# A change to a kernel

A Trainium2 kernel in raw Bass. Each change is traced through the code before it is run; then its result is given, and at the end why.

## The inputs

From the reference program:

~~~python
kernel_name = 'mk_xattn_seq_d1_seqx_r2_d9de99'
~~~

The reference program's inputs, by name, type and shape:

~~~text
x: float32 [16, 512, 1024]
ctx_2048: float32 [16, 512, 1024]
L0_xattn_theta_w: float32 [256, 512]
L0_xattn_theta_b: float32 [256]
L0_xattn_phi_w: float32 [256, 512]
L0_xattn_phi_b: float32 [256]
L0_xattn_g_w: float32 [256, 512]
L0_xattn_g_b: float32 [256]
L0_xattn_w_w: float32 [512, 256]
L0_xattn_w_b: float32 [512]
L0_xattn_bn_gamma: float32 [512]
L0_xattn_bn_beta: float32 [512]
L0_xattn_bn_mean: float32 [512]
L0_xattn_bn_var: float32 [512]
~~~

## The kernel

This version passes the check below. Lines that stand in the diff are not repeated here, as marked.

~~~python
from contextlib import ExitStack
import concourse.bass as bass
from concourse import mybir
F32 = mybir.dt.float32
F32R = mybir.dt.float32r
BF16 = mybir.dt.bfloat16
ALU = mybir.AluOpType
ACT = mybir.ActivationFunctionType
P = 128
EPS = 1e-5
def xattn_kernel(nc, x, ctx_in, theta_w, theta_b, phi_w, phi_b, g_w, g_b, w_w, w_b,
                 bn_gamma, bn_beta, bn_mean, bn_var, out):
    B, C, N = x.shape
    CI = theta_w.shape[0]
    KC = C // P
    KI = CI // P
    HALF = 512
    NH = N // HALF
    CH = N // P
    QT = 4
# ... lines 21 to 42 stand in the diff
        def sem(name):
            return ctx.enter_context(nc.semaphore(name))
        x_sb = [sb(f"x_sb{p}", [P, KC, N]) for p in range(2)]
        ctx_sb = sb("ctx_sb", [P, NK, QN])
        ctxT = sb("ctxT", [P, RING, C])
        ctxT_hi = sb("ctxT_hi", [P, CH, C], F32R)
        ctxT_lo = sb("ctxT_lo", [P, CH, C], F32R)
        x_hi = sb("x_hi", [P, KC, N], F32R)
        x_lo = sb("x_lo", [P, KC, N], F32R)
        th_hi = sb("th_hi", [P, KI, N], F32R)
        th_lo = sb("th_lo", [P, KI, N], F32R)
        gram_hi = sb("gram_hi", [P, UPPER], F32R)
        gram_lo = sb("gram_lo", [P, UPPER], F32R)
# ... lines 56 to 63 stand in the diff
        wt_lo = sb("wt_lo", [P, KC, CI], F32R)
        wp_hi = sb("wp_hi", [P, KC, CI], F32R)
        wp_lo = sb("wp_lo", [P, KC, CI], F32R)
        z_hi = sb("z_hi", [P, KC, C], F32R)
        z_lo = sb("z_lo", [P, KC, C], F32R)
        phi_nat = sb("phi_nat", [P, KI, C])
        zb_row = sb("zb_row", [P, C])
        bp_row = sb("bp_row", [P, CI])
        ctx_sum = sb("ctx_sum", [P, C])
# ... lines 73 to 78 stand in the diff
        p1_raw = sb("p1_raw", [P, KI])
        p1 = sb("p1", [P, KI])
        vec_rows = sb("vec_rows", [5 * KC + 3 * KI, P])
        vec_cols = sb("vec_cols", [P, 5 * KC + 3 * KI])
        bt_col, bp_col, bg_col = (vec_cols[:, 5 * KC + i * KI:5 * KC + (i + 1) * KI] for i in range(3))
        nbp_col = sb("nbp_col", [P, KI])
# ... lines 85 to 90 stand in the diff
        wsT = x_sb[1][:, 3, :].rearrange("p (k o) -> p k o", k=KI)
        theta_nat = stage[:, 0:KI * C].rearrange("p (k c) -> p k c", k=KI)
# ... lines 93 to 106 stand in the diff
        wide_done = sem("wide_done")
        zb_done, zb_taken = sem("zb_done"), sem("zb_taken")
        split_hi = sem("split_hi")
        ctxT_made = sem("ctxT_made")
        ctxT_hi_made = sem("ctxT_hi_made")
        ctxT_lo_made = sem("ctxT_lo_made")
        ctxT_used = sem("ctxT_used")
        sum_split = sem("sum_split")
# ... lines 115 to 136 stand in the diff
                body(2 * t, t, 0, True, True)
                body(2 * t + 1, t, 1, True, True)
            body(B - 2, B // 2 - 1, 0, True, False)
            body(B - 1, B // 2 - 1, 1, False, False)
        block = ctx.enter_context(nc.Block())
        @block.sync
        def _(sp):
            def load_ctx(b):
                src = ctx_in[b].rearrange("(k q) (a n) -> a q k n", q=32, a=QT)
                for a in range(QT):
                    sp.dma_start(ctx_sb[32 * a:32 * a + 32, :, :], src[a]).then_inc(in_ctx, 16)
            def load_x(b, par):
                sp.dma_start(x_sb[par][:, :, :], x[b].rearrange("(m p) n -> p m n", p=P)).then_inc(in_x[par], 16)
            sp.dma_start(w_nat, w_w.rearrange("(m p) c -> p m c", p=P)).then_inc(in_w1, 16)
            row = 0
            for v in (w_b, bn_gamma, bn_beta, bn_mean, bn_var, theta_b, phi_b, g_b):
                rows = v.shape[0] // P
                sp.dma_start(vec_rows[row:row + rows, :], v.rearrange("(m p) -> m p", p=P)).then_inc(in_vec, 16)
                row += rows
            sp.dma_start(g_nat, g_w.rearrange("(k p) c -> p k c", p=P)).then_inc(in_w2, 16)
            load_ctx(0)
            sp.dma_start(phi_nat[:, :, :], phi_w.rearrange("(k p) c -> p k c", p=P)).then_inc(in_w3, 16)
            sp.dma_start(theta_nat, theta_w.rearrange("(k p) c -> p k c", p=P)).then_inc(in_w4, 16)
            sp.dma_start(bp_row[:, :], phi_b.partition_broadcast(P)).then_inc(in_bp, 16)
            load_x(0, 0)
            sp.wait_ge(ctxT_made, CH)
            load_ctx(1)
            sp.wait_ge(work_done, SETUP_GROUPS - 4)
            sp.wait_ge(zb_done, 1)
            load_x(1, 1)
            def body(b, half, par, nxt, nxt2):
                if nxt2:
# ... lines 169 to 175 stand in the diff
                    load_x(b + 2, par)
            batches(sp, body)
            sp.wait_ge(stored, 16 * KC * B)
        @block.gpsimd
        def _(pool):
            nc.gpsimd.memset(ident[:, :], 0.0).then_inc(ident_done, 1)
            pool.wait_ge(ident_done, 1)
            nc.gpsimd.affine_select(out=ident[:, :], in_=ident[:, :], compare_op=ALU.not_equal, fill=1.0, base=0,
                                    pattern=[[-1, P]], channel_multiplier=1).then_inc(ident_done, 1)
            nc.gpsimd.memset(ones_r[:, :].bitcast(F32), 1.0).then_inc(ones_done, 1)
            def prep_ctx(b, first=False):
                for c in range(CH):
                    src = ctxT[:, c % RING, :]
                    if first:
                        pool.wait_ge(ctxT_made, c + 1)
                    else:
                        if c == 0:
                            pool.wait_ge(sum_split, 2 * b)
                        pool.wait_ge(ctxT_hi_made, CH * b + (c + 1))
                        nc.gpsimd.tensor_tensor(ctxT_lo[:, c, :], src, f(ctxT_hi[:, c, :]),
                                                ALU.subtract).then_inc(ctxT_lo_made, 1)
                    if c == 0:
                        nc.gpsimd.tensor_copy(ctx_sum[:, :], src).then_inc(ctxT_used, 1)
                    else:
                        pool.wait_ge(ctxT_used, CH * b + c)
                        if c == CH - 1:
                            nc.gpsimd.tensor_tensor(sum_hi[:, :], ctx_sum[:, :], src, ALU.add).then_inc(sum_split, 1)
                        nc.gpsimd.tensor_tensor(ctx_sum[:, :], ctx_sum[:, :], src, ALU.add).then_inc(ctxT_used, 1)
                pool.wait_ge(ctxT_used, CH * b + CH)
                pool.wait_ge(sum_split, 2 * b + 1)
                nc.gpsimd.tensor_tensor(sum_lo[:, :], ctx_sum[:, :], f(sum_hi[:, :]), ALU.subtract).then_inc(sum_split, 1)
            def prep_x(b, par):
                for k in range(KC):
                    pool.wait_ge(x_hi_made, KC * b + (k + 1))
                    nc.gpsimd.tensor_tensor(x_lo[:, k, :], x_sb[par][:, k, :], f(x_hi[:, k, :]),
                                            ALU.subtract).then_inc(x_lo_made, 1)
            prep_ctx(0, first=True)
            prep_x(0, 0)
            def body(b, half, par, nxt, nxt2):
                if nxt:
                    prep_ctx(b + 1)
                    prep_x(b + 1, 1 - par)
            batches(pool, body)
        @block.scalar
        def _(act):
            def hi(dst, src, sem_):
                nc.scalar.activation(dst, src, ACT.Copy).then_inc(sem_, 1)
            def ctx_hi(b, c):
                act.wait_ge(ctxT_made, CH * b + (c + 1))
                hi(ctxT_hi[:, c, :], ctxT[:, c % RING, :], ctxT_hi_made)
            def prep_x(b, half, par):
# ... lines 227 to 232 stand in the diff
                ctx_hi(0, c)
            for g in range(KC):
                act.wait_ge(work_done, 3 + g)
                hi(z_hi[:, g, :], wbank[(2 + g) % NW][:, :], split_hi)
            for g, dst in ((6, wp_hi[:, 0:2, :]), (7, wp_hi[:, 2:4, :]), (8, wt_hi[:, 0:2, :]), (9, wt_hi[:, 2:4, :])):
                act.wait_ge(work_done, g + 1)
# ... lines 239 to 267 stand in the diff
                theta(1)
                if nxt:
                    prep_x(b + 1, half + (1 if par else 0), 1 - par)
            batches(act, body)
        @block.vector
        def _(dve):
            steps = [0]
            def chain(ins):
                steps[0] += 1
                ins.then_inc(vec_step, 1)
                dve.wait_ge(vec_step, steps[0])
            def transpose_chunk(b, c, free):
                if free:
                    dve.wait_ge(ctxT_used, CH * b + (c + 1 - RING))
                nc.vector.transpose(ctxT[:, c % RING, :].rearrange("p (k q) -> p k q", q=32),
                                    ctx_sb[:, :, 32 * c:32 * c + 32]).then_inc(ctxT_made, 1)
            dve.wait_ge(vec_turned, 1)
            chain(nc.vector.tensor_copy(vec_cols[:, :], gbank[1][:, 0:5 * KC + 3 * KI]))
            wb_, gamma_, beta_, mean_, var_ = (vec_cols[:, i * KC:(i + 1) * KC] for i in range(5))
            ve, root, r0, r2, r3, r4, wm = (tmp[:, i, :] for i in range(7))
            chain(nc.vector.tensor_scalar(ve, var_, EPS, None, ALU.add))
            dve.wait_ge(root_done, 1)
            chain(nc.vector.reciprocal(r0, root))
            chain(nc.vector.tensor_tensor(r2, r0, r0, ALU.mult))
            chain(nc.vector.tensor_tensor(r3, r2, ve, ALU.mult))
            chain(nc.vector.tensor_scalar(r4, r3, -0.5, 1.5, ALU.mult, ALU.add))
            chain(nc.vector.tensor_tensor(r2, r0, r4, ALU.mult))
            chain(nc.vector.tensor_tensor(scale[:, :], r2, gamma_, ALU.mult))
            chain(nc.vector.tensor_tensor(wm, wb_, mean_, ALU.subtract))
            chain(nc.vector.tensor_tensor(r3, wm, scale[:, :], ALU.mult))
            chain(nc.vector.tensor_tensor(const[:, :], r3, beta_, ALU.add))
            nc.vector.tensor_scalar(nbp_col[:, :], bp_col[:, :], float(N), None, ALU.mult).then_inc(wide_done, 1)
            dve.wait_ge(in_w1, 16)
            for m in range(KC):
                nc.vector.tensor_scalar(ws_nat[:, m, :], w_nat[:, m, :], scale[:, m:m + 1], 1.0 / N,
                                        ALU.mult, ALU.mult).then_inc(wide_done, 1)
            dve.wait_ge(ones_done, 1)
            for k in range(KI):
                nc.vector.tensor_scalar(bg_wide[:, k, :], f(ones_r[:, :]), bg_col[:, k:k + 1], None,
                                        ALU.mult).then_inc(wide_done, 1)
            for k in range(KI):
                dve.wait_ge(work_done, k + 1)
                nc.vector.tensor_copy(wsT[:, k, :], wbank[k][:, :]).then_inc(work_free, 1)
            dve.wait_ge(in_ctx, 16 * QT)
            def first_lo(c):
                dve.wait_ge(ctxT_hi_made, c + 1)
                nc.vector.tensor_tensor(ctxT_lo[:, c, :], ctxT[:, c % RING, :], f(ctxT_hi[:, c, :]),
                                        ALU.subtract).then_inc(ctxT_lo_made, 1)
            for c in range(CH):
                transpose_chunk(0, c, c >= RING)
                if c > 0:
                    first_lo(c - 1)
            first_lo(CH - 1)
            for g in range(KC):
                dve.wait_ge(split_hi, g + 1)
                nc.vector.tensor_tensor(z_lo[:, g, :], wbank[(2 + g) % NW][:, :], f(z_hi[:, g, :]),
                                        ALU.subtract).then_inc(work_free, 1)
            dve.wait_ge(zb_done, 1)
            nc.vector.tensor_copy(zb_row[:, :], gbank[0][:, :]).then_inc(zb_taken, 1)
            for g, dh, dl in ((6, wp_hi[:, 0:2, :], wp_lo[:, 0:2, :]), (7, wp_hi[:, 2:4, :], wp_lo[:, 2:4, :]),
                              (8, wt_hi[:, 0:2, :], wt_lo[:, 0:2, :]), (9, wt_hi[:, 2:4, :], wt_lo[:, 2:4, :])):
                dve.wait_ge(split_hi, g - 1)
                nc.vector.tensor_tensor(dl, wbank[g % NW][:, :].rearrange("p (k c) -> p k c", k=2), f(dh),
                                        ALU.subtract).then_inc(work_free, 1)
            dve.wait_ge(in_bp, 16)
# ... lines 333 to 376 stand in the diff
                    nc.vector.tensor_tensor(t_lo[:, m, :], stage[:, r * CI:(r + 1) * CI], f(t_hi[:, m, :]),
                                            ALU.subtract).then_inc(t_lo_made, 1)
                for r, m in enumerate(T_ORDER):
                    dve.wait_ge(t_done, KC * b + (r + 1))
                    nc.vector.scalar_tensor_tensor(out=stage[:, r * CI:(r + 1) * CI], in0=bp_row[:, :],
                                                   scalar=s_col[:, m:m + 1],
                                                   in1=gbank[T_BANK[r]][:, 0:CI],
                                                   op0=ALU.mult, op1=ALU.add).then_inc(t_taken, 1)
# ... lines 385 to 395 stand in the diff
                                                   scalar=p1[:, k:k + 1], in1=gbank[Q_BANK[k]][:, :],
                                                   op0=ALU.mult, op1=ALU.add).then_inc(q_taken, 1)
                    if k > 0:
                        q_lo_part(k - 1)
                q_lo_part(KI - 1)
# ... lines 401 to 410 stand in the diff
        @block.tensor
        def _(pe):
            def mm(dst, lhsT, rhs, start, stop):
                return nc.tensor.matmul(dst, lhsT, rhs, start=start, stop=stop, skip_group_check=True)
            def setup():
                pe.wait_ge(ident_done, 2)
                pe.wait_ge(in_vec, 16 * 8)
                rows = 5 * KC + 3 * KI
                nc.tensor.transpose(gbank[1][:, 0:rows], vec_rows[:, :], ident[0:rows, 0:rows]).then_inc(vec_turned, 1)
                pe.wait_ge(wide_done, 1 + KC)
                for k in range(KI):
                    for m in range(KC):
                        ins = nc.tensor.transpose(wbank[k][:, m * P:(m + 1) * P], ws_nat[:, m, k * P:(k + 1) * P],
                                                  ident[:, :])
                    ins.then_inc(work_done, 1)
                pe.wait_ge(in_w2, 16)
                pe.wait_ge(work_free, KI)
                for j in range(KC):
                    for k in range(KI):
                        ins = nc.tensor.matmul(wbank[(2 + j) % NW][:, :], g_nat[:, k, j * P:(j + 1) * P], wsT[:, k, :],
                                               start=k == 0, stop=k == KI - 1)
                    ins.then_inc(work_done, 1)
                pe.wait_ge(wide_done, 1 + KC + KI)
                for k in range(KI):
                    ins = nc.tensor.matmul(gbank[0][:, :], bg_wide[:, k, :], wsT[:, k, :], start=k == 0,
                                           stop=k == KI - 1)
                ins.then_inc(zb_done, 1)
                for name, nat, first in ((in_w3, phi_nat, 6), (in_w4, theta_nat, 8)):
                    pe.wait_ge(name, 16)
                    for g in range(2):
                        pe.wait_ge(work_free, first + g - NW + 1)
                        for j in range(2):
                            for k in range(KI):
                                c = 2 * g + j
                                ins = nc.tensor.transpose(
                                    wbank[(first + g) % NW][:, j * CI + k * P:j * CI + (k + 1) * P],
                                    nat[:, k, c * P:(c + 1) * P], ident[:, :])
# ... lines 448 to 490 stand in the diff
                    for j in range(KC):
                        g_h, g_l = gram_block(gram_hi, low_hi, j, m), gram_block(gram_lo, low_lo, j, m)
                        mm(dst, g_h, wp_hi[:, j, :], j == 0, False)
                        mm(dst, g_h, wp_lo[:, j, :], False, False)
                        ins = mm(dst, g_l, wp_hi[:, j, :], False, j == KC - 1)
                    ins.then_inc(t_done, 1)
# ... lines 497 to 514 stand in the diff
                pe.wait_ge(t_taken, KC * b + 3)
                for r, j in enumerate(T_ORDER):
                    pe.wait_ge(t_lo_made, KC * b + (r + 1))
                    for k in range(KI):
                        dst = gbank[Q_BANK[k]][:, :]
                        t_h, t_l = t_hi[:, j, k * P:(k + 1) * P], t_lo[:, j, k * P:(k + 1) * P]
                        mm(dst, t_h, z_hi[:, j, :], r == 0, False)
                        mm(dst, t_h, z_lo[:, j, :], False, False)
                        ins = mm(dst, t_l, z_hi[:, j, :], False, r == KC - 1)
                        if r == KC - 1:
# ... lines 525 to 549 stand in the diff
_INS = ['x', 'ctx_2048', 'L0_xattn_theta_w', 'L0_xattn_theta_b', 'L0_xattn_phi_w', 'L0_xattn_phi_b',
        'L0_xattn_g_w', 'L0_xattn_g_b', 'L0_xattn_w_w', 'L0_xattn_w_b', 'L0_xattn_bn_gamma',
        'L0_xattn_bn_beta', 'L0_xattn_bn_mean', 'L0_xattn_bn_var']
_OUT = ((16, 512, 1024), 'float32')
def kernel(**inputs):
    import numpy as _np
    import concourse.bacc as _bacc
    from concourse import mybir as _mybir
    from concourse.bass_utils import run_bass_kernel_spmd as _run
    nc = _bacc.Bacc("TRN2", target_bir_lowering=False, num_devices=1, dynamic_dma_scratch_size=1024)
    arrays, args = {}, []
    for name in _INS:
        a = _np.ascontiguousarray(inputs[name])
        arrays[f"in_{name}_dram"] = a
        args.append(nc.dram_tensor(f"in_{name}_dram", a.shape, _mybir.dt.from_np(a.dtype), kind="ExternalInput").ap())
    shape, dtype = _OUT
    args.append(nc.dram_tensor("out_0_dram", shape, _mybir.dt.from_np(_np.dtype(dtype)), kind="ExternalOutput").ap())
    xattn_kernel(nc, *args)
    r = _run(nc, [arrays], core_ids=[0])
    return r.results[0]["out_0_dram"]
~~~

## The check

Each version is built for the chip and then run in the instruction-level simulator with its race detector on. The run must end, and the outputs must be finite and agree with the reference within bounds. A version can fail by a data race, a semaphore race, a deadlock, NaN or inf, wrong values, a read of memory that it has not written, or a refusal by the build. The simulator fills memory that was never written with NaN and refuses most reads of bytes that still belong to an earlier tile. The race detector takes semaphore waits and drains, with what follows from them, as order. Queue order serves between TensorE's matmuls and transposes, except in the row-tile case below; on another engine it does not order a compute instruction's write after an earlier compute instruction's read, whatever the distance. It also counts as data races, when nothing orders them, two engines on one PSUM bank and 32-partition quadrant, reads included; two matmuls from different row tiles of one tiling mode into one bank and quadrant; and two Pool instructions in which different Q7 cores both read or both write the same 16 partitions, the cores being counted from each operand's start partition. A wait on an engine's compute instruction covers its earlier compute instructions. Most reads of SBUF or PSUM bytes last written under another tensor's name are refused, padding included.

## Change 1, to the kernel above

~~~diff
--- before.py
+++ after.py
@@ -21,22 +21,22 @@
     QN = N // QT
     NK = C // 32
     RING = 4
-    EARLY = 6
     assert CH * 32 == QN and NH * HALF == N
-    ROW0 = [sum((KC - r) * P for r in range(i)) for i in range(KC)]
-    UPPER = ROW0[-1] + P
-    BANK_OF_ROW = [0, 1, 2, 2]
-    BANK_SPAN = [(ROW0[0], ROW0[1]), (ROW0[1], ROW0[2]), (ROW0[2], UPPER)]
-    LOWER = [(3, 2), (2, 1), (3, 1), (1, 0), (2, 0), (3, 0)]
+    HELD = [(0, 0), (0, 1), (0, 2), (1, 1), (1, 2), (1, 3), (2, 2), (2, 3), (3, 0), (3, 3)]
+    UPPER = len(HELD) * P
+    BANK_SPAN = [(0, 3 * P), (3 * P, 6 * P), (6 * P, UPPER)]
+    LOWER = [(3, 2), (0, 3), (1, 0), (2, 1), (3, 1), (2, 0)]
+    TURNED_EARLY = [(0, 0, 0), (1, 1, 0), (2, 2, 0), (3, 1, 1), (4, 2, 1), (6, 2, 2), (8, 0, 3)]
+    TURNED_LATE = [(5, 3, 1), (7, 3, 2), (9, 3, 3)]
+    LAST_OF_BANK = (2, 5, 9)
+    PLAIN = [(0, 3, 0), (3, 6, 5), (6, 9, 10), (9, 10, 15)]
     T_BANK = [0, 1, 2, 0]
     Q_BANK = [1, 2]
-    T_ORDER = [3, 2, 1, 0]
+    T_ORDER = [2, 3, 1, 0]
     NW = 5
     SETUP_GROUPS = 10
-    G_S, G_LOW, G_TH, G_OUT = 0, 1, 3, 7
-    GROUPS = G_OUT + KC * NH
-    def seq(b, pos):
-        return b * GROUPS + (SETUP_GROUPS + pos)
+    NO = KC * NH
+    NT = KI * NH
     with ExitStack() as ctx:
         def sb(name, shape, dt=F32):
             return ctx.enter_context(nc.sbuf_tensor(name, shape, dt))
@@ -56,8 +56,7 @@
         low_hi = sb("low_hi", [P, len(LOWER), P], F32R)
         low_lo = sb("low_lo", [P, len(LOWER), P], F32R)
         stage = sb("stage", [P, UPPER])
-        t_hi = sb("t_hi", [P, KC, CI], F32R)
-        t_lo = sb("t_lo", [P, KC, CI], F32R)
+        mt = sb("mt", [P, KC, C], F32R)
         q_hi = sb("q_hi", [P, KI, C], F32R)
         q_lo = sb("q_lo", [P, KI, C], F32R)
         wt_hi = sb("wt_hi", [P, KC, CI], F32R)
@@ -73,6 +72,7 @@
         sum_hi = sb("sum_hi", [P, C], F32R)
         sum_lo = sb("sum_lo", [P, C], F32R)
         ident = sb("ident", [P, P])
+        ident_r = sb("ident_r", [P, P], F32R)
         ones_r = sb("ones_r", [P, P], F32R)
         junk = sb("junk", [P, KI, C], BF16)
         s_col = sb("s_col", [P, KC])
@@ -85,6 +85,9 @@
         tmp = sb("tmp", [P, 8, KC])
         const = sb("const", [P, KC])
         scale = sb("scale", [P, KC])
+        m_flat = mt[:, :, :].rearrange("p a b -> p (a b)")
+        t_hi = mt[:, 0:2, :].rearrange("p a (b c) -> p (a b) c", b=2)
+        t_lo = mt[:, 2:4, :].rearrange("p a (b c) -> p (a b) c", b=2)
         g_nat = x_sb[1][:, 0, :].rearrange("p (k c) -> p k c", k=KI)
         w_nat = x_sb[1][:, 1, :].rearrange("p (m c) -> p m c", m=KC)
         ws_nat = x_sb[1][:, 2, :].rearrange("p (m c) -> p m c", m=KC)
@@ -93,14 +96,17 @@
         bg_wide = stage[:, KI * C:KI * C + KI * P].rearrange("p (k c) -> p k c", k=KI)
         gbank = [ctx.enter_context(nc.psum_tensor(f"gbank{i}", [P, HALF], F32)) for i in range(3)]
         wbank = [ctx.enter_context(nc.psum_tensor(f"wbank{i}", [P, HALF], F32)) for i in range(NW)]
-        def bank(pos):
-            return wbank[(SETUP_GROUPS + pos) % NW]
+        M_BANK = [wbank[0], wbank[3], wbank[0], wbank[3]]
+        S_BANK = wbank[4]
+        LOW_BANK = [wbank[0], wbank[3]]
+        TH_BANK = [[wbank[1], wbank[2]], [wbank[4], wbank[0]]]
+        OUT_BANK = [[wbank[1], wbank[2]], [wbank[3], gbank[0]], [wbank[4], wbank[0]], [wbank[1], wbank[2]]]
         in_w1, in_w2, in_w3, in_vec, in_bp = (sem(n) for n in ("in_w1", "in_w2", "in_w3", "in_vec", "in_bp"))
         in_w4 = sem("in_w4")
         in_ctx = sem("in_ctx")
         in_x = [sem(f"in_x{p}") for p in range(2)]
         stored = sem("stored")
-        ident_done, ones_done = sem("ident_done"), sem("ones_done")
+        ident_done, ones_done, ident_r_made = sem("ident_done"), sem("ones_done"), sem("ident_r_made")
         vec_step = sem("vec_step")
         vec_turned = sem("vec_turned")
         root_done = sem("root_done")
@@ -115,22 +121,28 @@
         x_hi_made, x_lo_made = sem("x_hi_made"), sem("x_lo_made")
         gram_chunk = sem("gram_chunk")
         gram_row = sem("gram_row")
+        m_done, m_made = sem("m_done"), sem("m_made")
         gram_f32 = sem("gram_f32")
         gram_hi_made, gram_lo_made = sem("gram_hi_made"), sem("gram_lo_made")
-        low_hi_made = sem("low_hi_made")
-        s_made = sem("s_made")
-        th_hi_made = sem("th_hi_made")
+        low_done, low_hi_made, low_lo_made = (sem(n) for n in ("low_done", "low_hi_made", "low_lo_made"))
+        s_done, s_made, s_taken = (sem(n) for n in ("s_done", "s_made", "s_taken"))
+        th_done, th_hi_made, th_lo_made = (sem(n) for n in ("th_done", "th_hi_made", "th_lo_made"))
         t_done, t_taken, t_hi_made, t_lo_made = (sem(n) for n in ("t_done", "t_taken", "t_hi_made", "t_lo_made"))
         q_done, q_taken, q_hi_made, q_lo_made = (sem(n) for n in ("q_done", "q_taken", "q_hi_made", "q_lo_made"))
         work_done = sem("work_done")
         work_free = sem("work_free")
+        out_done = sem("out_done")
         def f(ap):
             return ap.bitcast(F32)
-        def upper(tile, j, i):
-            at = ROW0[j] + (i - j) * P
+        def held(tile, j, i):
+            at = HELD.index((j, i)) * P
             return tile[:, at:at + P]
         def gram_block(up, low, j, i):
-            return upper(up, j, i) if j <= i else low[:, LOWER.index((j, i)), :]
+            return held(up, j, i) if (j, i) in HELD else low[:, LOWER.index((j, i)), :]
+        def gram_bank(place):
+            i = min(place // 3, 2)
+            at = place * P - BANK_SPAN[i][0]
+            return gbank[i][:, at:at + P]
         def batches(eng, body):
             with_pairs = (B - 2) // 2
             with eng.Fori(0, with_pairs) as t:
@@ -169,7 +181,7 @@
                     sp.wait_ge(ctxT_made, CH * b + 2 * CH)
                     load_ctx(b + 2)
                 for m in range(KC):
-                    sp.wait_ge(work_free, seq(b, G_OUT + NH * (m + 1)))
+                    sp.wait_ge(work_free, NO * b + (SETUP_GROUPS + NH * (m + 1)))
                     sp.dma_start(out[b].rearrange("(m p) n -> m p n", p=P)[m], x_sb[par][:, m, :]).then_inc(stored, 16)
                 if nxt2:
                     sp.wait_ge(stored, b * (16 * KC) + 16 * KC)
@@ -227,6 +239,8 @@
                 act.wait_ge(in_x[par], 16 * half + 16)
                 for k in range(KC):
                     hi(x_hi[:, k, :], x_sb[par][:, k, :], x_hi_made)
+            act.wait_ge(ident_done, 2)
+            hi(ident_r[:, :], ident[:, :], ident_r_made)
             act.wait_ge(vec_step, 2)
             nc.scalar.activation(tmp[:, 1, :], tmp[:, 0, :], ACT.Sqrt).then_inc(root_done, 1)
             for c in range(CH):
@@ -239,29 +253,41 @@
                 hi(dst, wbank[g % NW][:, :].rearrange("p (k c) -> p k c", k=2), split_hi)
             prep_x(0, 0, 0)
             def body(b, half, par, nxt, nxt2):
-                if nxt:
-                    for c in range(EARLY):
-                        act.wait_ge(gram_chunk, (CH - 1) * b + (c + 1))
+                def next_hi(c):
+                    if nxt:
+                        act.wait_ge(gram_chunk, CH * b + (c + 1))
                         ctx_hi(b + 1, c)
+                for i in range(KC):
+                    if i < KC - 1:
+                        act.wait_ge(m_done, (KC - 1) * b + (i + 1))
+                    else:
+                        next_hi(0)
+                        act.wait_ge(gram_chunk, CH * b + CH)
+                    hi(mt[:, i, :], M_BANK[i][:, :], m_made)
+                next_hi(1)
                 for i, (a, z) in enumerate(BANK_SPAN):
-                    act.wait_ge(gram_row, 3 * b + (i + 1))
-                    hi(stage[:, a:z], gbank[i][:, 0:z - a], gram_f32)
+                    act.wait_ge(gram_f32, 3 * b + (i + 1))
+                    hi(gram_hi[:, a:z], stage[:, a:z], gram_hi_made)
+                next_hi(2)
                 for g in range(2):
-                    act.wait_ge(work_done, seq(b, G_LOW + g + 1))
+                    act.wait_ge(low_done, 2 * b + (g + 1))
                     hi(low_hi[:, 3 * g:3 * g + 3, :],
-                       bank(G_LOW + g)[:, 0:3 * P].rearrange("p (j c) -> p j c", j=3), low_hi_made)
+                       LOW_BANK[g][:, 0:3 * P].rearrange("p (j c) -> p j c", j=3), low_hi_made)
                 def theta(m):
                     for h in range(NH):
-                        act.wait_ge(work_done, seq(b, G_TH + NH * m + h + 1))
-                        nc.scalar.activation(th_hi[:, m, h * HALF:(h + 1) * HALF], bank(G_TH + NH * m + h)[:, :],
+                        act.wait_ge(th_done, NT * b + (NH * m + h + 1))
+                        nc.scalar.activation(th_hi[:, m, h * HALF:(h + 1) * HALF], TH_BANK[m][h][:, :],
                                              ACT.Identity, bias=bt_col[:, m:m + 1]).then_inc(th_hi_made, 1)
+                next_hi(3)
                 theta(0)
-                if nxt:
-                    for c in range(EARLY, CH):
-                        ctx_hi(b + 1, c)
+                next_hi(4)
+                next_hi(5)
                 for r, m in enumerate(T_ORDER):
+                    if r == 2:
+                        next_hi(6)
                     act.wait_ge(t_taken, KC * b + (r + 1))
                     hi(t_hi[:, m, :], stage[:, r * CI:(r + 1) * CI], t_hi_made)
+                next_hi(7)
                 for k in range(KI):
                     act.wait_ge(q_taken, KI * b + (k + 1))
                     hi(q_hi[:, k, :], stage[:, k * C:(k + 1) * C], q_hi_made)
@@ -333,44 +359,43 @@
             def body(b, half, par, nxt, nxt2):
                 if nxt:
                     dve.wait_ge(in_ctx, b * (16 * QT) + 32 * QT)
-                    for c in range(EARLY):
+                    for c in range(RING):
                         transpose_chunk(b + 1, c, True)
-                dve.wait_ge(work_done, seq(b, G_S + 1))
-                s_all = bank(G_S)
-                for i in range(KC):
-                    nc.vector.tensor_tensor_reduce(junk[:, 0, i * P:(i + 1) * P], s_all[:, i * P:(i + 1) * P], ident[:, :], 1.0, 0.0,
-                                                   ALU.mult, ALU.add, s_col[:, i:i + 1]).then_inc(s_made, 1)
-                for k in range(KI):
-                    if k == 1:
-                        dve.wait_ge(s_made, 6 * b + KC)
-                    ins = nc.vector.tensor_tensor_reduce(junk[:, 1 - k, :], s_all[:, :], phi_nat[:, k, :], 1.0, 0.0,
-                                                         ALU.mult, ALU.add, p1_raw[:, k:k + 1])
-                    ins.then_inc(s_made, 1)
-                dve.wait_ge(s_made, 6 * b + 6)
-                nc.vector.tensor_tensor(p1[:, :], p1_raw[:, :], nbp_col[:, :], ALU.add).then_inc(work_free, 1)
+                for i, (a, z, m) in enumerate(PLAIN):
+                    g = min(i, 2)
+                    if i < 3:
+                        dve.wait_ge(gram_row, 3 * b + (i + 1))
+                    at = a * P - BANK_SPAN[g][0]
+                    ins = nc.vector.tensor_tensor(stage[:, a * P:z * P], gbank[g][:, at:at + (z - a) * P],
+                                                  f(m_flat[:, m * P:(m + z - a) * P]), ALU.add)
+                    if i != 2:
+                        ins.then_inc(gram_f32, 1)
                 for i, (a, z) in enumerate(BANK_SPAN):
-                    dve.wait_ge(gram_f32, 3 * b + (i + 1))
-                    nc.vector.tensor_copy(gram_hi[:, a:z], stage[:, a:z]).then_inc(gram_hi_made, 1)
                     dve.wait_ge(gram_hi_made, 3 * b + (i + 1))
                     nc.vector.tensor_tensor(gram_lo[:, a:z], stage[:, a:z], f(gram_hi[:, a:z]),
                                             ALU.subtract).then_inc(gram_lo_made, 1)
                 for g in range(2):
                     dve.wait_ge(low_hi_made, 2 * b + (g + 1))
                     nc.vector.tensor_tensor(low_lo[:, 3 * g:3 * g + 3, :],
-                                            bank(G_LOW + g)[:, 0:3 * P].rearrange("p (j c) -> p j c", j=3),
+                                            LOW_BANK[g][:, 0:3 * P].rearrange("p (j c) -> p j c", j=3),
                                             f(low_hi[:, 3 * g:3 * g + 3, :]),
-                                            ALU.subtract).then_inc(work_free, 1)
+                                            ALU.subtract).then_inc(low_lo_made, 1)
                 def theta(m):
                     for h in range(NH):
-                        dve.wait_ge(th_hi_made, KI * NH * b + (NH * m + h + 1))
+                        dve.wait_ge(th_hi_made, NT * b + (NH * m + h + 1))
                         cols = slice(h * HALF, (h + 1) * HALF)
-                        nc.vector.scalar_tensor_tensor(out=th_lo[:, m, cols], in0=bank(G_TH + NH * m + h)[:, :],
+                        nc.vector.scalar_tensor_tensor(out=th_lo[:, m, cols], in0=TH_BANK[m][h][:, :],
                                                        scalar=bt_col[:, m:m + 1], in1=f(th_hi[:, m, cols]),
-                                                       op0=ALU.add, op1=ALU.subtract).then_inc(work_free, 1)
+                                                       op0=ALU.add, op1=ALU.subtract).then_inc(th_lo_made, 1)
+                dve.wait_ge(s_done, b + 1)
+                for i in range(KC):
+                    nc.vector.tensor_tensor_reduce(junk[:, 0, i * P:(i + 1) * P], S_BANK[:, i * P:(i + 1) * P], ident[:, :], 1.0, 0.0,
+                                                   ALU.mult, ALU.add, s_col[:, i:i + 1]).then_inc(s_made, 1)
                 theta(0)
                 if nxt:
-                    for c in range(EARLY, CH):
-                        transpose_chunk(b + 1, c, True)
+                    transpose_chunk(b + 1, 4, True)
+                    transpose_chunk(b + 1, 5, True)
+                dve.wait_ge(s_made, 6 * b + KC)
                 def t_lo_part(r):
                     m = T_ORDER[r]
                     dve.wait_ge(t_hi_made, KC * b + (r + 1))
@@ -385,11 +410,19 @@
                     if r > 0:
                         t_lo_part(r - 1)
                 t_lo_part(KC - 1)
+                for k in range(KI):
+                    nc.vector.tensor_tensor_reduce(junk[:, k, :], S_BANK[:, :], phi_nat[:, k, :], 1.0, 0.0,
+                                                   ALU.mult, ALU.add, p1_raw[:, k:k + 1]).then_inc(s_made, 1)
+                dve.wait_ge(s_made, 6 * b + 6)
+                nc.vector.tensor_tensor(p1[:, :], p1_raw[:, :], nbp_col[:, :], ALU.add).then_inc(s_taken, 1)
+                if nxt:
+                    transpose_chunk(b + 1, 6, True)
+                    transpose_chunk(b + 1, 7, True)
                 def q_lo_part(k):
                     dve.wait_ge(q_hi_made, KI * b + (k + 1))
                     nc.vector.tensor_tensor(q_lo[:, k, :], stage[:, k * C:(k + 1) * C], f(q_hi[:, k, :]),
                                             ALU.subtract).then_inc(q_lo_made, 1)
-                dve.wait_ge(work_free, seq(b, G_S + 1))
+                dve.wait_ge(s_taken, b + 1)
                 for k in range(KI):
                     dve.wait_ge(q_done, KI * b + (k + 1))
                     nc.vector.scalar_tensor_tensor(out=stage[:, k * C:(k + 1) * C], in0=zb_row[:, :],
@@ -401,10 +434,9 @@
                 theta(1)
                 for m in range(KC):
                     for h in range(NH):
-                        pos = G_OUT + NH * m + h
                         cols = slice(h * HALF, (h + 1) * HALF)
-                        dve.wait_ge(work_done, seq(b, pos + 1))
-                        nc.vector.scalar_tensor_tensor(out=x_sb[par][:, m, cols], in0=bank(pos)[:, :],
+                        dve.wait_ge(out_done, NO * b + (NH * m + h + 1))
+                        nc.vector.scalar_tensor_tensor(out=x_sb[par][:, m, cols], in0=OUT_BANK[m][h][:, :],
                                                        scalar=const[:, m:m + 1], in1=x_sb[par][:, m, cols],
                                                        op0=ALU.add, op1=ALU.add).then_inc(work_free, 1)
             batches(dve, body)
@@ -448,43 +480,62 @@
                         ins.then_inc(work_done, 1)
             setup()
             pe.wait_ge(zb_taken, 1)
+            pe.wait_ge(ident_r_made, 1)
             def body(b, half, par, nxt, nxt2):
-                def own(pos):
-                    pe.wait_ge(work_free, seq(b, pos - NW + 1))
+                def hi_of(c, i):
+                    return ctxT_hi[:, c, i * P:(i + 1) * P]
+                pe.wait_ge(work_free, NO * b + (SETUP_GROUPS + 4 - NO))
                 for c in range(CH):
-                    pe.wait_ge(ctxT_lo_made, CH * b + (c + 1))
-                    for i in range(KC):
-                        base = 0 if i < 3 else ROW0[3] - ROW0[2]
-                        dst = gbank[BANK_OF_ROW[i]][:, base:base + C - i * P]
-                        h_i = ctxT_hi[:, c, i * P:(i + 1) * P]
-                        l_i = ctxT_lo[:, c, i * P:(i + 1) * P]
-                        mm(dst, h_i, ctxT_hi[:, c, i * P:], c == 0 and i < 3, False)
-                        mm(dst, h_i, ctxT_lo[:, c, i * P:], False, False)
-                        ins = mm(dst, l_i, ctxT_hi[:, c, i * P:], False, c == CH - 1)
-                        if c == CH - 1 and i != 2:
+                    pe.wait_ge(ctxT_hi_made, CH * b + (c + 1))
+                    mm(gbank[0][:, 0:3 * P], hi_of(c, 0), ctxT_hi[:, c, 0:3 * P], c == 0, False)
+                    mm(gbank[1][:, 0:3 * P], hi_of(c, 1), ctxT_hi[:, c, P:4 * P], c == 0, False)
+                    mm(gbank[2][:, 0:2 * P], hi_of(c, 2), ctxT_hi[:, c, 2 * P:4 * P], c == 0, False)
+                    mm(gbank[2][:, 2 * P:4 * P], hi_of(c, 3),
+                       ctxT_hi[:, c, :].rearrange("p (k q) -> p k q", q=P)[:, 0::3, :], False, False)
+                for i in range(KC):
+                    if i < 2:
+                        pe.wait_ge(work_free, NO * b + (SETUP_GROUPS + (6, 3)[i] - NO))
+                    else:
+                        pe.wait_ge(m_made, KC * b + (i - 1))
+                    for c in range(CH):
+                        if i == 0:
+                            pe.wait_ge(ctxT_lo_made, CH * b + (c + 1))
+                        ins = mm(M_BANK[i][:, :], hi_of(c, i), ctxT_lo[:, c, :], c == 0, c == CH - 1)
+                        if i == KC - 1:
+                            ins.then_inc(gram_chunk, 1)
+                    if i < KC - 1:
+                        ins.then_inc(m_done, 1)
+                pe.wait_ge(work_free, NO * b + (SETUP_GROUPS + 5 - NO))
+                pe.wait_ge(sum_split, 2 * b + 2)
+                mm(S_BANK[:, :], ones_r[:, :], sum_hi[:, :], True, False)
+                mm(S_BANK[:, :], ones_r[:, :], sum_lo[:, :], False, True).then_inc(s_done, 1)
+                def turned(blocks):
+                    for place, j, i in blocks:
+                        ins = mm(gram_bank(place), mt[:, j, i * P:(i + 1) * P], ident_r[:, :], False,
+                                 place in LAST_OF_BANK)
+                        if place in LAST_OF_BANK:
                             ins.then_inc(gram_row, 1)
-                    if c < CH - 1:
-                        ins.then_inc(gram_chunk, 1)
-                    if c == CH - 3:
-                        own(G_S)
-                        pe.wait_ge(sum_split, 2 * b + 2)
-                        mm(bank(G_S)[:, :], ones_r[:, :], sum_hi[:, :], True, False)
-                        mm(bank(G_S)[:, :], ones_r[:, :], sum_lo[:, :], False, True).then_inc(work_done, 1)
+                pe.wait_ge(m_made, KC * b + 3)
+                turned(TURNED_EARLY)
+                pe.wait_ge(m_made, KC * b + 4)
+                turned(TURNED_LATE)
                 def theta(m, ks):
                     for k in ks:
-                        if k == 0:
-                            for h in range(NH):
-                                own(G_TH + NH * m + h)
+                        if k == 0 and m == 0:
+                            pe.wait_ge(work_free, NO * b + SETUP_GROUPS)
+                        if k == 0 and m == 1:
+                            pe.wait_ge(s_taken, b + 1)
+                            pe.wait_ge(low_lo_made, 2 * b + 1)
                         if m == 0:
                             pe.wait_ge(x_lo_made, KC * b + (k + 1))
                         w_h, w_l = wt_hi[:, k, m * P:(m + 1) * P], wt_lo[:, k, m * P:(m + 1) * P]
                         for w, src in ((w_h, x_hi), (w_h, x_lo), (w_l, x_hi)):
                             for h in range(NH):
                                 last = k == KC - 1 and w is w_l
-                                ins = mm(bank(G_TH + NH * m + h)[:, :], w, src[:, k, h * HALF:(h + 1) * HALF],
+                                ins = mm(TH_BANK[m][h][:, :], w, src[:, k, h * HALF:(h + 1) * HALF],
                                          k == 0 and src is x_hi and w is w_h, last)
                                 if last:
-                                    ins.then_inc(work_done, 1)
+                                    ins.then_inc(th_done, 1)
                 def t_block(r):
                     m = T_ORDER[r]
                     dst = gbank[T_BANK[r]][:, 0:CI]
@@ -497,18 +548,17 @@
                 theta(0, (0, 1))
                 pe.wait_ge(gram_f32, 3 * b + 3)
                 for g in range(2):
-                    own(G_LOW + g)
                     for n in range(3):
                         j, i = LOWER[3 * g + n]
-                        ins = nc.tensor.transpose(bank(G_LOW + g)[:, n * P:(n + 1) * P], upper(stage, i, j), ident[:, :])
-                    ins.then_inc(work_done, 1)
+                        ins = nc.tensor.transpose(LOW_BANK[g][:, n * P:(n + 1) * P], held(stage, i, j), ident[:, :])
+                    ins.then_inc(low_done, 1)
                 theta(0, (2, 3))
                 pe.wait_ge(gram_lo_made, 3 * b + 3)
+                pe.wait_ge(low_lo_made, 2 * b + 1)
                 t_block(0)
-                pe.wait_ge(work_free, seq(b, G_LOW + 1))
                 t_block(1)
+                pe.wait_ge(low_lo_made, 2 * b + 2)
                 t_block(2)
-                pe.wait_ge(work_free, seq(b, G_LOW + 2))
                 pe.wait_ge(t_taken, KC * b + 1)
                 t_block(3)
                 theta(1, (0, 1))
@@ -525,25 +575,27 @@
                             ins.then_inc(q_done, 1)
                 theta(1, (2, 3))
                 def out_part(m, k):
-                    if k == 0:
-                        for h in range(NH):
-                            own(G_OUT + NH * m + h)
                     q_h, q_l = q_hi[:, k, m * P:(m + 1) * P], q_lo[:, k, m * P:(m + 1) * P]
                     for w, src in ((q_h, th_hi), (q_h, th_lo), (q_l, th_hi)):
                         for h in range(NH):
                             last = k == KI - 1 and w is q_l
-                            ins = mm(bank(G_OUT + NH * m + h)[:, :], w, src[:, k, h * HALF:(h + 1) * HALF],
+                            ins = mm(OUT_BANK[m][h][:, :], w, src[:, k, h * HALF:(h + 1) * HALF],
                                      k == 0 and src is th_hi and w is q_h, last)
                             if last:
-                                ins.then_inc(work_done, 1)
+                                ins.then_inc(out_done, 1)
                 pe.wait_ge(q_lo_made, KI * b + 1)
+                pe.wait_ge(th_lo_made, NT * b + NH)
+                pe.wait_ge(low_lo_made, 2 * b + 2)
+                pe.wait_ge(t_taken, KC * b + 4)
                 out_part(0, 0)
                 out_part(1, 0)
                 pe.wait_ge(q_lo_made, KI * b + 2)
-                pe.wait_ge(work_free, seq(b, G_TH + KI * NH))
+                pe.wait_ge(th_lo_made, NT * b + NT)
                 out_part(0, 1)
                 out_part(1, 1)
                 for m in (2, 3):
+                    if m == 3:
+                        pe.wait_ge(work_free, NO * b + (SETUP_GROUPS + NH))
                     out_part(m, 0)
                     out_part(m, 1)
             batches(pe, body)
~~~

### Trace

**Step 1. The diff in order.**
- Constants: `EARLY`, `ROW0` and `seq` go; `HELD` (10 blocks, `UPPER` = 1280), new `LOWER`, `TURNED_*`, `PLAIN`, `T_ORDER=[2,3,1,0]`, `NO`=8, `NT`=4.
- Buffers: `mt` [P,4,512] replaces `t_hi`/`t_lo`, which become views of it; `ident_r` is added.
- PSUM: rotating `bank(pos)` becomes fixed. M uses wbank 0,3,0,3; S wbank 4; LOW 0,3; TH 1,2,4,0; OUT 1,2,3,g0,4,0,1,2.
- Semaphores: `m_done`, `m_made`, `low_done`, `low_lo_made`, `s_done`, `s_taken`, `th_done`, `th_lo_made`, `out_done`, `ident_r_made`. `work_free` now gets only 8 increments a batch, all from the output step.
- sync: the store wait uses `NO * b + (SETUP_GROUPS + NH*(m+1))`.
- scalar: makes `ident_r`, copies M to `mt`, and splits gram from `stage`; `next_hi` is spread out.
- vector: adds `gbank + mt` into `stage`, moves the S reductions, spreads the transposes.
- tensor: hi·hi gram, four M groups, S, transposes of M accumulated into gram, new waits.

**Step 2. Is the gram algebra right?** The block (j,i) needs HH + M(j,i) + M(i,j)^T. `turned` adds `mt[:, j, i*P:]` transposed. Place 1 is (0,1) and gets (1,0); place 5 is (1,3) and gets (3,1); place 8 is (3,0) and gets (0,3); place 9 gets (3,3). `PLAIN`: places 0-2 take M blocks 0,1,2; places 3-5 take 5,6,7; places 6-8 take 10,11,12, that is (2,2),(2,3),(3,0); place 9 takes 15. All match.

**Step 3. Is accumulation in `gbank[2]` sound?** Row 3's `mm(gbank[2][:, 2*P:4*P], ..., False, False)` has no start, and the preceding row-2 matmul starts at c=0. The Trainium skill's PSUM page says a first matmul clears the whole bank's bits, so row 3's first write overwrites. The `[:, 0::3, :]` source gives column blocks 0 and 3, matching (3,0),(3,3). The `turned` matmuls use start False and add, as intended.

**Step 4. Lower blocks and T order.** `LOWER` transposes held (2,3),(3,0),(0,1),(1,2),(1,3),(0,2), all in `HELD`. T blocks 0 and 1 are m=2 and m=3; they need (3,2) and (0,3), both in group 0, guarded by `low_lo_made, 2*b+1`. m=1 and m=0 come after `2*b+2`. This is consistent.

**Step 5. Do `t_hi`/`t_lo` over `mt` race?** ACT writes `t_hi` after `t_taken`, which follows `t_done`, which PE issues after `turned`. DVE's own `mt` reads precede its `gram_f32` increments; the unincremented i=2 add is covered by the i=3 one. ACT waits `gram_f32, 3*b+3` and DVE waits `gram_hi_made, 3*b+3` before writing `t_lo`. Next batch, ACT's `mt` write waits `m_done`, and PE has by then passed `t_lo_made, KC*b+4`. Ordered.

**Step 6. Bank reuse in a middle batch.** The gram wait is `8b+6`, i.e. four outputs of batch b-1, which covers gbank 0 (output 3); gbanks 1 and 2 were read earlier on DVE. M0 on wbank 0 waits for six outputs (output 5 is wbank 0). M1 on wbank 3 waits for three (output 2 is wbank 3). S on wbank 4 waits for five (output 4). TH0 waits for all eight. Steady state holds.

**Step 7. Bank reuse at b=0.** The constants are now measured against setup. Setup increments `work_free`: wsT gives 1,2; `z_lo` gives 3 to 6; groups 6,7,8,9 give 7,8,9,10. Their banks are `wbank[g % NW]`: group 6 in 1, group 7 in 2, group 8 in 3, group 9 in 4.
- Gram start waits 10+4-8 = 6.
- M0 (wbank 0, last setup user group 5, increment 6) waits 10+6-8 = 8: enough.
- M1 (wbank 3, last setup user group 8, increment 9) waits 10+3-8 = 5; the strongest earlier wait is 8. That is one short.
- S (wbank 4, last user group 9, increment 10) waits 10+5-8 = 7: short as well.

**Step 8. Does some other wait close M1 at b=0?** Before M1, PE passes `zb_taken, 1` (DVE issues it before groups 6 to 9), `ident_r_made, 1` (ACT issues it before the ctx copies), `ctxT_hi_made` up to 8 (ACT's ctx loop, before its z copies) and `ctxT_lo_made` up to 8. For b=0 the last comes from DVE's `first_lo`, also before the z loop. Setup's own largest `work_free` wait is 8+1-5+1 = 5. `m_made` is first awaited at i=2, after M1 has written. So neither ACT's `hi(dst, wbank[g % NW]...)` for g=8 nor DVE's `tensor_tensor(dl, wbank[g % NW]...)` for g=8 is ordered before `mm(M_BANK[1][:, :], hi_of(c, 1), ctxT_lo[:, 0, :], True, ...)`.

The reads may well finish early, since 32 gram matmuls and 8 M0 matmuls lie between. But elapsed work is not a semaphore edge, and the matmul writes the bytes those engines read.

**Step 9. S at b=0.** `m_made, KC*b+2` places ACT's group 9 read before S, since ACT's setup precedes its body. DVE's group 9 read carries increment 10, and nothing awaited by PE implies it: `sum_split, 2` comes from Pool, whose chain for batch 0 leads to early DVE transposes. This is a second unordered pair, on wbank 4.

**Step 10. Remaining places.** LOW reuses wbank 0 and 3 after `gram_f32, 3*b+3`, and the fourth M copy precedes that through `m_made`. TH1 on wbank 4 waits `s_taken`, and on wbank 0 `low_lo_made, 2*b+1`. OUT on wbank 3 waits `low_lo_made` 2, gbank 0 waits `t_taken` 4, wbanks 1 and 2 wait `th_lo_made`. OUT m=2 follows `th_lo_made, NT*b+NT`; m=3 waits two outputs. `ctxT` ring: chunks 0 to 3 early, the rest interleaved on both ACT and DVE; ACT's `next_hi(0)` waits only the first `gram_chunk`, which M3 reaches after `m_made` 2, so no cycle appears.

**Step 11. Weighing.** Values and progress look sound. The fault met first is in batch 0: M1 writes wbank 3 with `work_free` known only to be 8 while group 8's reads are signalled by 9, followed by the same shortfall on wbank 4. With no wait or drain ordering these pairs, the detector should report a PSUM data race.

Verdict before the run: it fails with a data race (chance of passing: 17 in 100).

### Result

The version failed with a data race.

~~~text
PsumBankConflict: PSUM bank conflict (core 0): PE WRITE(wbank3) and the earlier Activation READ(wbank3) both use PSUM bank 6, partitions 0-31, and nothing orders them: the earlier instruction is Activation instruction #17 and engine PE is only synchronized with Activation instructions through #16.
Prior Instruction I-519 : ACT Activation wait:S[work_done]>=9 out=[dt.float32r@wt_hi_set:[[1024, 128], [1, 512]]] in=[dt.float32@wbank3_set:[[512, 128], [1, 512]], 0, 1, 0] func=ActivationFunctionType.Copy  update:S[split_hi]++1
Current Instruction I-1607 :  PE Matmult wait:S[work_free]>=R[PE_tmp_1563] out=[dt.float32@wbank3_set:[[512, 128], [1, 512]]] in=[dt.float32r@ctxT_lo_set:[[4096, 128], [1, 512]], dt.float32r@ctxT_hi_set+128:[[4096, 128], [1, 128]]] start_tensor_calc=True stop_tensor_calc=False tile_size=(128, 128) tile_position=(0, 0) 
~~~

## Trying a fix

Steps 7 and 8 found it: Activation #17 is group 8's `wt_hi` read of `wbank3`; PE covers only #16 before M1. Step 9's `wbank[4]` read needs `work_free` 10 too. Separately, `next_hi(6)` precedes the `t_hi_made` that DVE needs before chunk 6, a hidden deadlock.

~~~diff
--- before.py
+++ after.py
@@ -284,8 +284,7 @@
                 next_hi(5)
                 for r, m in enumerate(T_ORDER):
-                    if r == 2:
-                        next_hi(6)
                     act.wait_ge(t_taken, KC * b + (r + 1))
                     hi(t_hi[:, m, :], stage[:, r * CI:(r + 1) * CI], t_hi_made)
+                next_hi(6)
                 next_hi(7)
                 for k in range(KI):
@@ -482,4 +481,5 @@
             pe.wait_ge(zb_taken, 1)
             pe.wait_ge(ident_r_made, 1)
+            pe.wait_ge(work_free, SETUP_GROUPS)
             def body(b, half, par, nxt, nxt2):
                 def hi_of(c, i):
~~~

Count 10 follows DVE's last setup read, itself after `split_hi` 8, so both engines' reads of `wbank[3]` and `wbank[4]` are ordered. Setup alone supplies it, without a cycle. ACT now finishes all four T copies before awaiting chunk 6, which DVE transposes after `t_lo_part(KC - 1)`. No space is added. Steady-state bank waits recount correctly; an unseen race or numerical bound remains the main risk. Chance of passing: 85 in 100.

The patched version passed the check.

The run confirms that the two edits together pass; neither was tested alone, so the hang at `next_hi(6)` is read from the code, and the patched version was not run on a chip. The wait cures the race with some order to spare: batch 0's gram matmuls, which waited for 6, now also wait for the reads of groups 6 to 9, and its M0 matmuls, which waited for 8, for those of groups 8 and 9, an overlap given up once. Moving `next_hi(6)` gives up its place between the T copies.

## Why change 1 failed

The check's text and the PSUM page of the Trainium skill both require order between two engines on one bank and quadrant. Before the change `own(pos)` gave it: the awaited count and the bank index both advanced with `pos`, so each wait covered that bank's last user, setup groups included.

The hazard is real on a chip: that page gives a collision error, wrong reads and no stall, and a late read would find overwritten data. Whether the two would overlap in time was not measured.

The second fault's rule is that an in-order queue must not wait for something that the other queue gives only after a later step of the first. ACT's `next_hi(6)` stood before the copy that gives `t_hi_made` 4b+3, which DVE's `t_lo_part(2)` awaits ahead of chunk 6.

The trace in hindsight. The forecast was right. Steps 7 and 8 decided it and hold.

Step 10 is false in "so no cycle appears". The step names only the `gram_chunk` wait of `next_hi` and leaves out the `ctxT_made` wait in `ctx_hi`; at r == 2 that wait is for 8(b+1)+7, which DVE's chunk 6 gives, and it closes the cycle told above. By the code batch 0 would hang there, later than the race; this was not run. Step 11's "Values and progress look sound" is false in "progress" for the same reason.

Step 9's second pair, DVE's group 9 read against S on wbank4, holds in the code but is not named by the message; the patched version orders it through the wait for 10.

To carry over. When rotating PSUM banks become fixed ones, recompute for the first batch which setup group last used each bank and compare its release count with the largest value waited for before the first write there, or find another wait that implies that release. When a wait is moved between two engines' interleaved loops, walk both queues past it for a cycle.
